# A change to a kernel

A Trainium2 kernel in raw Bass. Each change is traced through the code before it is run; then its result is given, and at the end why.

## The inputs

From the reference program:

~~~python
kernel_name = 'mk_seq_preln_d1_jaxref_r4_7b5705'
_drawn_inputs = setup_inputs
def setup_inputs(seed: int=0):
    np.random.seed(seed)
    _w = jnp.asarray
    def _L0_attn_setup():
        import jax, jax.numpy as jnp
        import numpy as np
        D_MODEL = 512
        N_HEADS = 32
        N_KV_HEADS = 8
        D_K = D_MODEL // N_HEADS
        REPS = N_HEADS // N_KV_HEADS
        B, S = (2, 512)
        key = jax.random.key(seed)
        ks = jax.random.split(key, 6)
        sd = 1.0 / np.sqrt(D_MODEL)
        return {'x': jax.random.normal(ks[0], (B, S, D_MODEL), jnp.float32), 'Wq': jax.random.normal(ks[1], (D_MODEL, N_HEADS * D_K), jnp.float32) * sd, 'bq': jnp.zeros((N_HEADS * D_K,), jnp.float32), 'Wk': jax.random.normal(ks[2], (D_MODEL, N_KV_HEADS * D_K), jnp.float32) * sd, 'bk': jnp.zeros((N_KV_HEADS * D_K,), jnp.float32), 'Wv': jax.random.normal(ks[3], (D_MODEL, N_KV_HEADS * D_K), jnp.float32) * sd, 'bv': jnp.zeros((N_KV_HEADS * D_K,), jnp.float32), 'Wo': jax.random.normal(ks[4], (N_HEADS * D_K, D_MODEL), jnp.float32) * sd, 'bo': jnp.zeros((D_MODEL,), jnp.float32)}
    _L0_attn_in = _L0_attn_setup()
    def _L0_ffn_setup():
        import jax, jax.numpy as jnp
        import numpy as np
        NUM_EXPERTS_PER_TOK = 2
        key = jax.random.key(seed)
        k1, k2, k3, k4 = jax.random.split(key, 4)
        B, S, D, O, E = (4, 512, 512, 512, 8)
        x = jax.random.normal(k1, (B, S, D), dtype=jnp.float32)
        gate_w = jax.random.normal(k2, (E, D), dtype=jnp.float32) * (1.0 / np.sqrt(D))
        expert_w = jax.random.normal(k3, (E, O, D), dtype=jnp.float32) * (1.0 / np.sqrt(D))
        expert_b = jax.random.normal(k4, (E, O), dtype=jnp.float32) * 0.01
        return {'x': x, 'gate_w': gate_w, 'expert_w': expert_w, 'expert_b': expert_b}
    _L0_ffn_in = _L0_ffn_setup()
    _d = {'L0_attn_x': _L0_attn_in['x'], 'L0_attn_Wq': _L0_attn_in['Wq'], 'L0_attn_bq': _L0_attn_in['bq'], 'L0_attn_Wk': _L0_attn_in['Wk'], 'L0_attn_bk': _L0_attn_in['bk'], 'L0_attn_Wv': _L0_attn_in['Wv'], 'L0_attn_bv': _L0_attn_in['bv'], 'L0_attn_Wo': _L0_attn_in['Wo'], 'L0_attn_bo': _L0_attn_in['bo'], 'L0_ffn_gate_w': _L0_ffn_in['gate_w'], 'L0_ffn_expert_w': _L0_ffn_in['expert_w'], 'L0_ffn_expert_b': _L0_ffn_in['expert_b']}
    _x0 = _d['L0_attn_x']
    _d['L0_attn_x'] = jax.random.normal(jax.random.fold_in(jax.random.key(seed), 1), (1, 2048, 512), dtype=_x0.dtype)
    del _x0
    return _d
def setup_inputs(seed=0):
    import zlib
    import numpy as np
    out = dict(_drawn_inputs(seed))
    spreads = {'L0_attn_bq': (0.0, 0.312),
     'L0_attn_bk': (0.0, 0.8),
     'L0_attn_bv': (0.0, 0.1),
     'L0_attn_bo': (0.0, 0.1)}
    factors = {'L0_ffn_expert_b': 8.0}
    for name, (base, spread) in spreads.items():
        noise = np.random.default_rng([zlib.crc32(name.encode()), seed]).standard_normal(out[name].shape)
        drawn = base * np.exp(spread * noise) if base else spread * noise
        out[name] = jnp.asarray(drawn.astype(out[name].dtype))
    for name, factor in factors.items():
        out[name] = (out[name] * factor).astype(out[name].dtype)
    return out
~~~

## The kernel

This version passes the check below. Parts that the changes do not touch are left out, as marked.

~~~python
from contextlib import ExitStack
import concourse.bass as bass
from concourse import mybir
ALU = mybir.AluOpType
ACT = mybir.ActivationFunctionType
AX = mybir.AxisListType
F32 = mybir.dt.float32
BF16 = mybir.dt.bfloat16
U32 = mybir.dt.uint32
F32R = mybir.dt.float32r
P = 128
EPS = 1e-5
def preln_attention_moe(nc, x, Wq, bq, Wk, bk, Wv, bv, Wo, bo, gate_w, expert_w, expert_b, out):
    _, T, D = x.shape
    E = gate_w.shape[1]
    KVD = Wk.shape[1]
    DK = 16
    G = KVD // DK
    REP = D // KVD
    KD = D // P
# ... lines 21 to 23 left out
    NKT = T // P
# ... lines 25 to 27 left out
    Q_PART = [0, 1, 2, 0, 1, 0]
    K_PART = [0, 0, 0, 1, 1, 2]
    NTERM = len(Q_PART)
    CROW = NTERM * DK
# ... lines 32 to 35 left out
    UNITS = NKT * REP
    SBANKS = [0, 1, 7]
    RING = [("score", u) for u in range(UNITS)]
    RING.insert(REP * 2 + 3, ("outputs", 0))
# ... lines 40 to 45 stand in the diff
    x_t = x.rearrange("a (n p) d -> p (a n) d", p=P)
    out_t = out.rearrange("a (n p) d -> p (a n) d", p=P)
    with ExitStack() as ctx:
        def sb(name, shape, dt=F32):
            return ctx.enter_context(nc.sbuf_tensor(name, shape, dt))
        def sem(name):
# ... lines 52 to 58 stand in the diff
        be_sb = sb("be_sb", [P, D])
        ident = sb("ident", [P, P])
# ... lines 61 to 66 stand in the diff
        rstd = sb("rstd", [P, TT])
        mv2 = sb("mv2", [P, NKT, 2])
        std2 = sb("std2", [P, NKT])
        rstd2 = sb("rstd2", [P, NKT])
# ... lines 71 to 74 left out
        negmax = sb("negmax", [REP * TT, P])
        shift = sb("shift", [REP * TT, 3, P], BF16)
# ... lines 77 to 91 stand in the diff
            made = []
            for turn in turns:
                with ExitStack() as stack:
                    made.append([stack.enter_context(nc.sbuf_tensor(name, shape, dt)) for name, shape, dt in turn])
            return made
# ... lines 97 to 105 stand in the diff
             ("arena_p", [P, 8192], F32),
# ... lines 107 to 119 stand in the diff
        xn = arena_p[:, 0:2048].rearrange("p (n d) -> p n d", d=D)
        xT = arena_p[:, 2048:4096].rearrange("p (k s) -> p k s", k=KD)
        wq_sb = arena_p[:, 4096:6144].rearrange("p (k n) -> p k n", k=KD)
        wk_sb = arena_p[:, 6144:6656].rearrange("p (k n) -> p k n", k=KD)
        wv_sb = arena_p[:, 6656:7168].rearrange("p (k n) -> p k n", k=KD)
# ... lines 125 to 131 left out
        x_ready = sem("x_ready")
        wa_dma = sem("wa_dma")
# ... lines 134 to 140 stand in the diff
        xn_ready = sem("xn_ready")
        t_full = sem("t_full")
# ... lines 143 to 177 left out
        we_split = sem("we_split")
        wlo_ready = sem("wlo_ready")
        elo_ready = sem("elo_ready")
        at_full = sem("at_full")
        at_hi = sem("at_hi")
        at_evac = sem("at_evac")
# ... lines 184 to 190 stand in the diff
        xt_full = sem("xt_full")
# ... lines 192 to 210 stand in the diff
        block = ctx.enter_context(nc.Block())
        @block.gpsimd
        def _(pool):
            pool.memset(ident[:, :], 0.0).then_inc(pool_step, 1)
# ... lines 215 to 232 stand in the diff
            pool.memset(k_st[CROW:SROW, 1:G, :], 1.0).then_inc(ones_ready, 1)
            pool.wait_ge(ones_ready, 2)
            pool.wait_ge(v_evac, 1 + NC)
            with pool.Fori(0, G) as g:
                pool.wait_ge(pv_done, PRING // REP + NKT * NC * g)
                pool.tensor_copy(v_cur[:, :, 0:DK], v_all[:, :, bass.ds(g * DK, DK)]).then_inc(v_ready, 1)
            pool.wait_ge(wc_dma, 16 * (4 + E))
            pool.wait_ge(s_full, UNITS * N)
            for c in range(NC):
                pool.dma_start(x2_all[:, c * TT:(c + 1) * TT, :], x_t[:, c * TT:(c + 1) * TT, :]).then_inc(xr_dma, 16)
                pool.wait_ge(xr_dma, 16 * (c + 1))
# ... lines 244 to 249 stand in the diff
                if c == 1:
                    sp.wait_ge(x_dma[0], 16)
                    sp.sem_inc(x_ready, 1)
                sp.dma_start(x_all[:, c * TT:(c + 1) * TT, :], x_t[:, c * TT:(c + 1) * TT, :]).then_inc(x_dma[c], 16)
            for c in range(1, NC):
                sp.wait_ge(x_dma[c], 16)
                sp.sem_inc(x_ready, 1)
            def wait_first(s, value):
                sp.wait_ge(s, value)
                sp.sem_inc(sp_passed, 1)
# ... lines 260 to 267 left out
            def load_keys(groups, done):
                for t in range(NTERM):
                    src = k_parts[K_PART[t]].rearrange("(g d) s -> d g s", d=DK)
                    sp.dma_start(k_st[t * DK:(t + 1) * DK, groups, :], src[:, groups, :]).then_inc(done, 16)
            def load_queries(j):
                g, qc, slot = j // NC, j % NC, j % SLOTS
                for t in range(NTERM):
                    src = q_parts[Q_PART[t]].rearrange("(f d) s -> d f s", d=DK)
# ... lines 276 to 311 left out
            def load_heads(c):
                src = heads_out[bass.ds(c, 1)].squeeze(0)
                sp.dma_start(at[:, bass.ds((c + 1) % 2, 1), :, :].squeeze(1),
                             src[:, :, 1:G + 1, :].rearrange("p t g f -> p t (g f)")).then_inc(at_dma, 16)
            sp.wait_ge(o_dma, 1 + 16 * (N - 2))
            sp.wait_ge(v_ready, G)
# ... lines 318 to 322 left out
            sp.wait_ge(o_dma, 1 + 16 * (N + 1))
            sp.wait_ge(at_dma, 16)
            load_heads(1)
            with sp.Fori(2, NC) as c:
# ... lines 327 to 334 stand in the diff
        def _(act):
            for s, n in ((t_evac, 2), (proj_evac, 5), (p_ready, 3)):
                act.sem_inc(s, n)
# ... lines 338 to 344 left out
            act.wait_ge(consts, 1)
# ... lines 346 to 377 left out
            with act.Fori(0, N) as i:
                for u in range(UNITS):
# ... lines 380 to 384 left out
                    act.activation(probs[:, u % PRING, :], bank[:, ring_bank(("score", u)), :],
                                   ACT.Exp, scale=SCALE).then_inc(p_ready, 1)
            copy_outputs(N)
            def hi(dst, src):
                return act.activation(dst, src, ACT.Copy)
            def expert_hi(e, dst):
                hi(dst, we_raw[:, bass.ds(e, 1), :, :].squeeze(1)).then_inc(we_split, 1)
            def attention_hi(c):
                for t in range(TT):
                    act.wait_ge(at_full, TT * c + t + 1)
                    hi(atT_hi[:, t % 2, :, :],
                       bank[:, 2 + t % 2, :].rearrange("p (k s) -> p k s", k=KD)).then_inc(at_hi, 1)
            act.wait_ge(pv_done, PRING // REP + NKT * N)
# ... lines 398 to 420 stand in the diff
            pe.wait_ge(consts, 4)
            def transpose_tile(n, src, ready, t):
                pe.wait_ge(ready, n[0])
                pe.wait_ge(t_evac, n[1])
                for k in range(KD):
                    mm = pe.transpose(bank[:, 6 + t % 2, k * P:(k + 1) * P], src[:, t, k * P:(k + 1) * P], ident[:, :])
                mm.then_inc(t_full, 1)
            with pe.Fori(0, NC) as c:
# ... lines 429 to 432 left out
                for u in range(5):
                    pe.wait_ge(proj_evac, 5 * c + u + 1)
                    for k in range(KD):
                        w = wk_sb[:, k, :] if u == 0 else wq_sb[:, k, (u - 1) * P:u * P]
                        mm = pe.matmul(bank[:, u, :], w, xT[:, k, :], start=(k == 0), stop=(k == KD - 1))
                    mm.then_inc(proj_full, 1)
                pe.wait_ge(v_evac, c + 1)
                for t in range(TT):
                    for k in range(KD):
                        mm = pe.matmul(bank[:, 5, t * KVD:(t + 1) * KVD], xT[:, k, t * P:(t + 1) * P],
                                       wv_sb[:, k, :], start=(k == 0), stop=(k == KD - 1))
                mm.then_inc(v_full, 1)
            def max_unit(j, m):
# ... lines 446 to 448 left out
                for q in range(2):
                    mm = pe.matmul(bank[:, 2 + 2 * (m % 2) + q, :], q_flat[0:CROW, bass.ds(qo, P)],
# ... lines 451 to 473 left out
            def value_product(i, kt):
                pe.wait_ge(p_ready, len(SBANKS) + UNITS * i + REP * (kt + 1))
                for h in range(REP):
                    mm = pe.matmul(bank[32 * h:32 * h + 32, 6, :], v_cur[:, kt, :],
# ... lines 478 to 480 left out
            def output_transpose(i):
# ... lines 482 to 486 left out
                for t in range(TT):
                    mm = pe.transpose(bank[:, B_OUT, t * P:(t + 1) * P], o_acc[:, t * P:(t + 1) * P], ident[:, :])
# ... lines 489 to 540 left out
            def product(out_, lhs, rhs, first=True, last=True):
                terms = [(lhs[0], rhs[0]), (lhs[1], rhs[0]), (lhs[0], rhs[1])]
                for q, (a, w) in enumerate(terms):
                    for k in range(KD):
                        mm = pe.matmul(out_, a(k), w(k), start=(q == 0 and k == 0), stop=(q == 2 and k == KD - 1))
                return mm
# ... lines 547 to 550 left out
            def transpose_attention(n, t, half):
                pe.wait_ge(at_evac, n + 1)
                for k in range(KD):
                    mm = pe.transpose(bank[:, 2 + t % 2, k * P:(k + 1) * P], at[:, half, t, k * P:(k + 1) * P], ident[:, :])
                mm.then_inc(at_full, 1)
            def attention_chunk(c, half, last):
                for t in range(TT):
                    if t < TT - 1:
                        transpose_attention(c * TT + t + 1, t + 1, half)
                    elif not last:
                        pe.wait_ge(at_dma, 16 * (c + 2))
                        transpose_attention(c * TT + TT, 0, 1 - half)
                    pe.wait_ge(at_evac, 2 + TT * c + t + 1)
                    pe.wait_ge(x2_ready, TT * c + t + 1)
                    product(bank[:, 4 + t % 2, :],
                            [lambda k: atT_hi[:, t % 2, k, :], lambda k: atT_lo[:, t % 2, k, :]],
                            [lambda k: wo_hi[:, k, :], lambda k: wo_lo[:, k, :]]).then_inc(wo_full, 1)
            pe.wait_ge(at_dma, 16)
# ... lines 569 to 629 stand in the diff
                    n[0] += 1
                    ins.then_inc(s, 1)
                    dve.wait_ge(s, base + n[0])
                    dve.sem_inc(dve_passed, 1)
                return link
            STEPS_N, STEPS_S = TT * 2 + 1, 5 * 2
            def normalise_chunk(c):
                link = chain(step_n, STEPS_N * c)
                dve.wait_ge(x_ready, c + 1)
                for t in range(TT):
                    link(dve.bn_stats(stats[:, t, :], x_all[:, bass.ds(c * TT + t, 1), :].squeeze(1)))
                for t in range(TT):
                    link(dve.bn_aggr(mv[:, t, :], stats[:, t, :]))
# ... lines 643 to 650 left out
            def split_chunk(c):
                link = chain(step_s, STEPS_S * c)
                for u in range(5):
                    dve.wait_ge(hi_ready, 5 * c + u + 1)
                    link(dve.tensor_tensor(qf[:, u, :], qf[:, u, :], parts[:, u, 0, :], ALU.subtract))
                    link(dve.tensor_copy(parts[:, u, 1, :], qf[:, u, :]))
                    dve.tensor_tensor(parts[:, u, 2, :], qf[:, u, :], parts[:, u, 1, :],
                                      ALU.subtract).then_inc(parts_ready, 1)
                dve.wait_ge(v_full, c + 1)
                dve.tensor_tensor(v_all[:, bass.ds(c * TT, TT), :], bank[:, 5, :].rearrange("p (t n) -> p t n", t=TT),
                                  bv_sb[:, :, :], ALU.add).then_inc(v_evac, 1)
            normalise_chunk(0)
            with dve.Fori(0, NC - 1) as c:
                normalise_chunk(c + 1)
                split_chunk(c)
            split_chunk(NC - 1)
# ... lines 667 to 673 stand in the diff
                               AX.X).then_inc(m_done, 1)
            def combine_max(j):
                dve.wait_ge(m_done, 2 + MUNITS * (j + 1))
                dve.reduce_max(max_q[:, :], max_kc[:, :].rearrange("p (r c) -> p r c", c=2),
                               AX.X).then_inc(maxq_ready, 1)
            def make_shift(j, part):
                base = 3 * j
                if part == 0:
                    dve.wait_ge(mT_full, j + 1)
                    dve.wait_ge(shift_dma, 1 + 48 * j)
                    dve.tensor_scalar(negmax[:, :], bank[0:REP * TT, B_MAX, 0:P], -1.0, None,
                                      ALU.mult).then_inc(neg_ready, 1)
# ... lines 686 to 732 left out
            def expert_lo(e, e_hi):
                dve.wait_ge(we_split, e + 1)
                dve.tensor_tensor(we_lo[:, bass.ds(e, 1), :, :].squeeze(1), we_raw[:, bass.ds(e, 1), :, :].squeeze(1), e_hi,
                                  ALU.subtract).then_inc(elo_ready, 1)
            def attention_lo(n, t):
                dve.wait_ge(at_hi, n + 1)
                dve.tensor_tensor(atT_lo[:, t % 2, :, :], bank[:, 2 + t % 2, :].rearrange("p (k s) -> p k s", k=KD),
                                  atT_hi[:, t % 2, :, :], ALU.subtract).then_inc(at_evac, 1)
            STEPS_C = TT * 2 + 1
            def attention_chunk(c, last):
                base = STEPS_C * c
                def passed(step):
                    dve.wait_ge(step_c, base + step)
                    dve.sem_inc(dve_passed, 1)
                for t in range(TT):
                    if not (last and t == TT - 1):
                        attention_lo(c * TT + t + 1, t + 1)
                    tile = x2_all[:, bass.ds(c * TT + t, 1), :].squeeze(1)
                    dve.wait_ge(wo_full, TT * c + t + 1)
# ... lines 752 to 758 stand in the diff
                    dve.wait_ge(x2_ready, 2 + TT * c + t + 1)
                    dve.sem_inc(dve_passed, 1)
# ... lines 761 to 764 left out
                dve.tensor_copy(mv2[:, bass.ds(c * TT, TT), :], mv[:, :, :]).then_inc(step_c, 1)
                passed(2 * TT + 1)
                dve.sem_inc(mv2_ready, 1)
            attention_lo(0, 0)
            with dve.Fori(0, NC - 1) as c:
# ... lines 770 to 772 left out
            dve.reciprocal(rstd2[:, :], std2[:, :]).then_inc(step_c, 1)
            dve.wait_ge(step_c, STEPS_C * NC + 1)
            def normalise_tile(n, b):
# ... lines 776 to 836 stand in the diff
    import numpy as np
    import concourse.bacc as bacc
# ... lines 839 to 841 left out
    for name in _INS:
# ... lines 843 to 845 left out
        if name == "L0_ffn_gate_w":
            a = a.T
        if name in ("L0_attn_bq", "L0_attn_bk"):
            a = a.reshape(-1, P).T
# ... lines 850 to 856 left out
~~~

## The check

Each version is built for the chip and then run in the instruction-level simulator with its race detector on. The run must end, and the outputs must be finite and agree with the reference within bounds. A version can fail by a data race, a semaphore race, a deadlock, NaN or inf, wrong values, a read of memory that it has not written, or a refusal by the build. The simulator fills memory that was never written with NaN and refuses most reads of bytes that still belong to an earlier tile. The race detector takes semaphore waits and drains, with what follows from them, as order. Queue order serves between TensorE's matmuls and transposes, except in the row-tile case below; on another engine it does not order a compute instruction's write after an earlier compute instruction's read, whatever the distance. It also counts as data races, when nothing orders them, two engines on one PSUM bank and 32-partition quadrant, reads included; two matmuls from different row tiles of one tiling mode into one bank and quadrant; and two Pool instructions in which different Q7 cores both read or both write the same 16 partitions, the cores being counted from each operand's start partition. A wait on an engine's compute instruction covers its earlier compute instructions. Most reads of SBUF or PSUM bytes last written under another tensor's name are refused, padding included.

## Change 1, to the kernel above

~~~diff
--- before.py
+++ after.py
@@ -40,6 +40,10 @@
     RING.insert(REP * 5 + 4, ("maxima", 0))
     assert len(RING) % len(SBANKS) == 0
     MUNITS = REP * TT * NKC // 2
+    NS = 2 * T // P + E - 1
+    SR = 4
+    slots_x = nc.dram_tensor("slots_x", [(NS + 1) * P, D], F32).ap()
+    slots_y = nc.dram_tensor("slots_y", [(NS + 1) * P, D], F32).ap()
     q_parts = nc.dram_tensor("q_parts", [3, D, T], BF16).ap()
     k_parts = nc.dram_tensor("k_parts", [3, KVD, T], BF16).ap()
     heads_out = nc.dram_tensor("heads_out", [NC, P, TT, G + 1, REP * DK], F32).ap()
@@ -52,7 +56,6 @@
             return ctx.enter_context(nc.semaphore(name))
         bank = ctx.enter_context(nc.psum_tensor("bank", [P, 8, CH], F32))
         v_cur = sb("v_cur", [P, NKT, 2 * DK])
-        wo_hi = sb("wo_hi", [P, KD, D], F32R)
         wg_sb = sb("wg_sb", [P, KD, E])
         wg_hi = sb("wg_hi", [P, KD, E], F32R)
         wg_lo = sb("wg_lo", [P, KD, E], F32R)
@@ -61,6 +64,13 @@
         bq_sb = sb("bq_sb", [P, KD])
         bk_sb = sb("bk_sb", [P, 1])
         bo_sb = sb("bo_sb", [P, D])
+        ones = sb("ones", [P, P])
+        before = sb("before", [P, P])
+        before_tile = sb("before_tile", [P, NKT + 1, E])
+        upto = sb("upto", [P, E, E])
+        rev = sb("rev", [P, NKT, E])
+        steps128 = sb("steps128", [P, E, NKT])
+        slot_no = sb("slot_no", [1, NS + 1, E])
         stats = sb("stats", [P, TT, 6])
         mv = sb("mv", [P, TT, 2])
         std = sb("std", [P, TT])
@@ -77,15 +87,10 @@
         o_acc = sb("o_acc", [P, CH])
         o_rec = sb("o_rec", [P, TT, REP, 1])
         o_norm = sb("o_norm", [P, TT, REP, DK])
-        iota_f = sb("iota_f", [P, E])
-        xn2 = sb("xn2", [P, 2, D])
-        logits = sb("logits", [P, 2, E])
-        top = sb("top", [P, 2, 8])
-        top_i = sb("top_i", [P, 2, 8], U32)
-        top_f = sb("top_f", [P, 2, 2])
-        g_exp = sb("g_exp", [P, 2, 3])
-        g_w = sb("g_w", [P, 2, 2])
-        g_tmp = sb("g_tmp", [P, 2, E])
+        gates = sb("gates", [P, NKT, E])
+        g_w = sb("g_w", [P, 2, NKT, 1])
+        slot_i = sb("slot_i", [P, 2, NKT], U32)
+        expert_i = sb("expert_i", [1, NS + 1], U32)
         g_pad = sb("g_pad", [P, 2, P])
         g_padT = sb("g_padT", [P, 2, P])
         def in_turn(*turns):
@@ -97,9 +102,29 @@
         with nc.sbuf_tensor("we_raw", [P, E, KD, D], F32) as we_raw:
             pass
         we_lo = sb("we_lo", [P, E, KD, D], F32R)
-        with nc.sbuf_tensor("wo_raw", [P, KD, D], F32) as wo_raw:
-            pass
-        wo_lo = sb("wo_lo", [P, KD, D], F32R)
+        ((wo_raw, wo_hi), (wo_lo,), (xn2, logits, logits2, pick, first, second, chosen, top, g_exp, totals, counts,
+                                     tiles_of, grid, grid8, slot_f, expert_cmp, expert_f)) = in_turn(
+            [("wo_raw", [P, KD, D], F32), ("wo_hi", [P, KD, D], F32R)],
+            [("wo_lo", [P, KD, D], F32R)],
+            [("xn2", [P, SR, D], F32),
+             ("logits", [P, NKT, E], F32),
+             ("logits2", [P, NKT, E], F32),
+             ("pick", [P, NKT, E], F32),
+             ("first", [P, NKT, E], F32),
+             ("second", [P, NKT, E], F32),
+             ("chosen", [P, NKT + 1, E], F32),
+             ("top", [P, 4, NKT, 1], F32),
+             ("g_exp", [P, 3, NKT, 1], F32),
+             ("totals", [P, P], F32),
+             ("counts", [P, E], F32),
+             ("tiles_of", [P, 3, E], F32),
+             ("grid", [P, E, NKT], F32),
+             ("grid8", [P, E, E], F32),
+             ("slot_f", [P, 2, NKT], F32),
+             ("expert_cmp", [1, NS + 1, E], F32),
+             ("expert_f", [1, NS + 1], F32)])
+        xs = sb("xs", [P, SR, D])
+        ys = sb("ys", [P, SR, D])
         (arena_q, arena_k, arena_p, v_all), = in_turn(
             [("arena_q", [P, 8192], F32),
              ("arena_k", [P, 8192], F32),
@@ -107,13 +132,10 @@
              ("v_all", [P, NKT, KVD], F32)])
         x2_all = sb("x2_all", [P, NKT, D])
         EA = 6
-        we_hi_a = sb("we_hi_a", [P, EA, KD, D], F32R)
-        (atT_hi, atT_lo, at), (we_hi_b, x2T_hi, x2T_lo) = in_turn(
-            [("atT_hi", [P, 2, KD, P], F32R), ("atT_lo", [P, 2, KD, P], F32R),
+        (early, atT_hi, atT_lo, at), (we_hi, x2T_hi, x2T_lo) = in_turn(
+            [("early", [P, EA, KD, D], F32R), ("atT_hi", [P, 2, KD, P], F32R), ("atT_lo", [P, 2, KD, P], F32R),
              ("at", [P, 2, TT, D], F32)],
-            [("we_hi_b", [P, E - EA, KD, D], F32R), ("x2T_hi", [P, 2, KD, P], F32R), ("x2T_lo", [P, 2, KD, P], F32R)])
-        def we_hi(e):
-            return we_hi_a[:, e, :, :] if e < EA else we_hi_b[:, e - EA, :, :]
+            [("we_hi", [P, E, KD, D], F32R), ("x2T_hi", [P, 2, KD, P], F32R), ("x2T_lo", [P, 2, KD, P], F32R)])
         x_all = arena_q[:, 0:8192].rearrange("p (n d) -> p n d", d=D)
         qf = arena_k[:, 1792:4352].rearrange("p (u s) -> p u s", u=5)
         parts = arena_k[:, 4352:8192].bitcast(BF16).rearrange("p (u a s) -> p u a s", u=5, a=3)
@@ -134,7 +156,7 @@
         wc_dma = sem("wc_dma")
         consts = sem("consts")
         ident_ready = sem("ident_ready")
-        iota_ready = sem("iota_ready")
+        eye_ready = sem("eye_ready")
         pool_step = sem("pool_step")
         mv_ready = sem("mv_ready")
         std_ready = sem("std_ready")
@@ -184,7 +206,6 @@
         wo_full = sem("wo_full")
         x2_ready = sem("x2_ready")
         step_c = sem("step_c")
-        step_g = sem("step_g")
         mv2_ready = sem("mv2_ready")
         std2_ready = sem("std2_ready")
         xn2_ready = sem("xn2_ready")
@@ -192,19 +213,32 @@
         xt_hi = sem("xt_hi")
         xt_evac = sem("xt_evac")
         gl_full = sem("gl_full")
-        gl_evac = sem("gl_evac")
+        step_g = sem("step_g")
         gd_ready = sem("gd_ready")
         ge_ready = sem("ge_ready")
+        chosen_ready = sem("chosen_ready")
+        tot_full = sem("tot_full")
+        tot_ready = sem("tot_ready")
+        rank_full = sem("rank_full")
+        slots_ready = sem("slots_ready")
+        expert_ready = sem("expert_ready")
+        zero_dma = sem("zero_dma")
+        sc_dma = [sem(f"sc_dma{b}") for b in range(SR)]
         gw_ready = sem("gw_ready")
         gT_full = sem("gT_full")
         gT_evac = sem("gT_evac")
+        bias_full = sem("bias_full")
+        bias_done = sem("bias_done")
+        xs_dma = [sem(f"xs_dma{b}") for b in range(SR)]
         y_full = sem("y_full")
-        y_done = sem("y_done")
+        y_evac = sem("y_evac")
+        ys_dma = [sem(f"ys_dma{b}") for b in range(SR)]
+        yt_dma = [sem(f"yt_dma{b}") for b in range(SR)]
+        sum1 = sem("sum1")
+        sum2 = sem("sum2")
         out_dma = sem("out_dma")
         sp_passed = sem("sp_passed")
         dve_passed = sem("dve_passed")
-        YU = E + 1
-        YR = 3
         def ring_bank(entry):
             return SBANKS[RING.index(entry) % len(SBANKS)]
         B_OUT, B_MAX = ring_bank(("outputs", 0)), ring_bank(("maxima", 0))
@@ -215,18 +249,36 @@
             pool.wait_ge(pool_step, 1)
             pool.affine_select(out=ident[:, :], in_=ident[:, :], compare_op=ALU.not_equal, fill=1.0,
                                base=0, pattern=[[-1, P]], channel_multiplier=1).then_inc(ident_ready, 1)
-            pool.iota(iota_f[:, :], [[1, E]], base=0, channel_multiplier=0,
-                      allow_small_or_imprecise_dtypes=True).then_inc(iota_ready, 1)
+            pool.memset(ones[:, :], 1.0).then_inc(pool_step, 1)
+            pool.memset(before[:, :], 1.0).then_inc(pool_step, 1)
+            pool.memset(upto[:, :, :], 1.0).then_inc(pool_step, 1)
+            pool.wait_ge(pool_step, 4)
+            pool.affine_select(out=before[:, :], in_=before[:, :], compare_op=ALU.is_gt, fill=0.0,
+                               base=0, pattern=[[1, P]], channel_multiplier=-1).then_inc(pool_step, 1)
+            pool.affine_select(out=upto[:, :, :], in_=upto[:, :, :], compare_op=ALU.is_ge, fill=0.0,
+                               base=0, pattern=[[1, E], [-1, E]], channel_multiplier=0).then_inc(pool_step, 1)
+            pool.iota(rev[:, :, :], [[0, NKT], [-1, E]], base=E, channel_multiplier=0,
+                      allow_small_or_imprecise_dtypes=True).then_inc(pool_step, 1)
+            pool.iota(steps128[:, :, :], [[0, E], [P, NKT]], base=0, channel_multiplier=0,
+                      allow_small_or_imprecise_dtypes=True).then_inc(pool_step, 1)
+            pool.iota(slot_no[:, :, :], [[1, NS + 1], [0, E]], base=0, channel_multiplier=0,
+                      allow_small_or_imprecise_dtypes=True).then_inc(pool_step, 1)
+            pool.wait_ge(eye_ready, 1)
+            pool.affine_select(out=before_tile[:, :, :], in_=before_tile[:, :, :], compare_op=ALU.is_gt, fill=0.0,
+                               base=0, pattern=[[E, NKT + 1], [0, E]], channel_multiplier=-1).then_inc(pool_step, 1)
             pool.dma_start(wo_raw[:, :, :], Wo.rearrange("(k p) n -> p k n", p=P)).then_inc(wc_dma, 16)
             pool.dma_start(wg_sb[:, :, :], gate_w.rearrange("(k p) n -> p k n", p=P)).then_inc(wc_dma, 16)
+            pool.wait_ge(pool_step, 10)
             pool.wait_ge(consts, 4)
+            for z in range(NS + 1):
+                pool.dma_start(slots_x[z * P:(z + 1) * P, :], be_sb[:, :]).then_inc(zero_dma, 16)
+            pool.wait_ge(zero_dma, 16 * (NS + 1))
             pool.dma_start(be_sb[0:E, :], expert_b).then_inc(wc_dma, 16)
             pool.dma_start(bo_sb[:, :], bo.partition_broadcast(P)).then_inc(wc_dma, 16)
             for e in range(E):
                 pool.dma_start(we_raw[:, e, :, :],
                                expert_w[e].rearrange("(k p) n -> p k n", p=P)).then_inc(wc_dma, 16)
             pool.wait_ge(ident_ready, 1)
-            pool.wait_ge(iota_ready, 1)
             pool.memset(k_st[CROW:SROW, 0, :], 1.0).then_inc(ones_ready, 1)
             pool.wait_ge(parts_stored, 1 + 16 * 5 * NC)
             pool.wait_ge(ones_ready, 1)
@@ -244,6 +296,21 @@
                 for t in range(TT):
                     tile = x2_all[:, c * TT + t, :]
                     pool.tensor_tensor(tile, tile, bo_sb[:, :], ALU.add).then_inc(xb_ready, 1)
+            pool.wait_ge(slots_ready, 1)
+            for n in range(NKT):
+                pool.wait_ge(xn2_ready, NKT + n + 1)
+                for a in range(2):
+                    pool.indirect_dma_start(slots_x, bass.IndirectOffsetOnAxis(ap=slot_i[:, a, n:n + 1], axis=0),
+                                            xn2[:, n % SR, :], None).then_inc(sc_dma[n % SR], 16)
+            for b in range(SR):
+                pool.wait_ge(ys_dma[b], 16 * (len(range(b, NS, SR)) + 1))
+            pool.wait_ge(xt_evac, 2 + NKT + NS)
+            for n in range(NKT):
+                pool.wait_ge(sum2, n + 1)
+                for a, buf in enumerate((xs, ys)):
+                    pool.indirect_dma_start(buf[:, n % SR, :], None, slots_y,
+                                            bass.IndirectOffsetOnAxis(ap=slot_i[:, a, n:n + 1],
+                                                                      axis=0)).then_inc(yt_dma[n % SR], 16)
         @block.sync
         def _(sp):
             for c in range(NC):
@@ -327,8 +394,27 @@
                 wait_first(at_full, TT * (c - 1))
                 wait_first(at_dma, 16 * c)
                 load_heads(c)
+            def load_slots(s, b):
+                sp.dma_start(xs[:, b, :], slots_x[bass.ds(s * P, P), :]).then_inc(xs_dma[b], 16)
+            def store_slots(s, b):
+                wait_first(y_evac, SR + s + 1)
+                sp.dma_start(slots_y[bass.ds(s * P, P), :], ys[:, b, :]).then_inc(ys_dma[b], 16)
+            for b in range(SR):
+                sp.wait_ge(sc_dma[b], 32 * (NKT // SR))
+            for b in range(SR):
+                load_slots(b, b)
+            with sp.Fori(0, (NS - SR) // SR) as m:
+                for b in range(SR):
+                    wait_first(xt_full, NKT + m * SR + b + 1)
+                    load_slots((m + 1) * SR + b, b)
+                    store_slots(m * SR + b, b)
+            for s in range((NS - SR) // SR * SR, NS):
+                if s + SR < NS:
+                    sp.wait_ge(xt_full, NKT + s + 1)
+                    load_slots(s + SR, s % SR)
+                store_slots(s, s % SR)
             with sp.Fori(0, NKT) as n:
-                wait_first(y_done, YR + YU * (n + 1))
+                wait_first(sum2, SR + n + 1)
                 sp.dma_start(out_t[:, bass.ds(n, 1), :], x2_all[:, bass.ds(n, 1), :]).then_inc(out_dma, 16)
             sp.wait_ge(out_dma, 16 * NKT)
         @block.scalar
@@ -398,23 +484,39 @@
             with act.Fori(0, NC - 1) as c:
                 attention_hi(c)
                 for q in range(2):
-                    expert_hi(2 * c + q, we_hi_a[:, bass.ds(2 * c + q, 1), :, :].squeeze(1))
+                    expert_hi(2 * c + q, early[:, bass.ds(2 * c + q, 1), :, :].squeeze(1))
             attention_hi(NC - 1)
             act.wait_ge(mv2_ready, NC)
             act.activation(std2[:, :], mv2[:, :, 1], ACT.Sqrt, bias=eps_sb[:, 0:1]).then_inc(std2_ready, 1)
             act.wait_ge(wo_full, NKT)
             for e in range(EA, E):
-                hi(we_hi(e), we_raw[:, e, :, :]).then_inc(we_split, 1)
-            def gate_tile(n, b):
-                act.wait_ge(xt_full, n + 1)
-                hi(x2T_hi[:, b, :, :], bank[:, 6, :].rearrange("p (k s) -> p k s", k=KD)).then_inc(xt_hi, 1)
-                act.wait_ge(gd_ready, n + 1)
-                act.activation(g_exp[:, b, 1:2], g_exp[:, b, 0:1], ACT.Exp).then_inc(ge_ready, 1)
-                act.wait_ge(gT_full, n + 1)
-                act.activation(g_padT[:, b, :], bank[:, 7, P:2 * P], ACT.Copy).then_inc(gT_evac, 1)
+                hi(we_hi[:, e, :, :], we_raw[:, e, :, :]).then_inc(we_split, 1)
+            def transposed_hi(q, b):
+                act.wait_ge(xt_full, q + 1)
+                hi(x2T_hi[:, b, :, :], bank[:, 5 + b, :].rearrange("p (k s) -> p k s", k=KD)).then_inc(xt_hi, 1)
+            def output_evac(s, b):
+                act.wait_ge(y_full, s + 1)
+                act.wait_ge(ys_dma[b], 16 * (s // SR + 1) if isinstance(s, int) else 16 * (s // SR) + 16)
+                act.activation(ys[:, b, :], bank[:, b, :], ACT.Copy).then_inc(y_evac, 1)
             with act.Fori(0, NKT // 2) as m:
                 for b in range(2):
-                    gate_tile(2 * m + b, b)
+                    transposed_hi(2 * m + b, b)
+            act.wait_ge(gd_ready, 1)
+            act.activation(g_exp[:, 1, :, :], g_exp[:, 0, :, :], ACT.Exp).then_inc(ge_ready, 1)
+            with act.Fori(0, NKT // 2) as m:
+                for b in range(2):
+                    act.wait_ge(gT_full, 2 * m + b + 1)
+                    act.activation(g_padT[:, b, :], bank[:, 7, b * P:(b + 1) * P], ACT.Copy).then_inc(gT_evac, 1)
+            def slot_step(s, b):
+                if not (isinstance(s, int) and s == NS - 1):
+                    transposed_hi(NKT + s + 1, (b + 1) % 2)
+                output_evac(s, b)
+            transposed_hi(NKT, 0)
+            with act.Fori(0, NS // SR) as m:
+                for b in range(SR):
+                    slot_step(m * SR + b, b)
+            for s in range(NS // SR * SR, NS):
+                slot_step(s, s % SR)
         @block.tensor
         def _(pe):
             pe.wait_ge(ident_ready, 1)
@@ -569,61 +671,77 @@
             transpose_attention(0, 0, 1)
             for c in range(NC):
                 attention_chunk(c, (c + 1) % 2, c == NC - 1)
-            def transpose_x(n, b):
-                pe.wait_ge(xn2_ready, n + 1)
+            def transpose_x(q, b, src):
+                pe.wait_ge(xt_evac, q + 1)
                 for k in range(KD):
-                    mm = pe.transpose(bank[:, 6, k * P:(k + 1) * P], xn2[:, b, k * P:(k + 1) * P], ident[:, :])
+                    mm = pe.transpose(bank[:, 5 + b, k * P:(k + 1) * P], src[:, k * P:(k + 1) * P], ident[:, :])
                 mm.then_inc(xt_full, 1)
             def halves(b):
                 return [lambda k: x2T_hi[:, b, k, :], lambda k: x2T_lo[:, b, k, :]]
-            def gate_logits(n, b):
-                pe.wait_ge(xt_evac, n + 1)
-                product(bank[:, 7, 0:E], halves(b),
-                        [lambda k: wg_hi[:, k, :], lambda k: wg_lo[:, k, :]]).then_inc(gl_full, 1)
-            def transpose_gate(n, b):
-                pe.wait_ge(gw_ready, n + 1)
-                pe.transpose(bank[:, 7, P:2 * P], g_pad[:, b, :], ident[:, :]).then_inc(gT_full, 1)
-            def expert(n, b, e):
-                pe.wait_ge(y_done, YU * n + e + 1)
-                product(bank[:, e % YR, :], halves(b),
-                        [lambda k: we_hi(e)[:, k, :], lambda k: we_lo[:, e, k, :]]).then_inc(y_full, 1)
-            def expert_tile(n, b, first, last):
-                nb = 1 - b
-                for e in range(E):
-                    if e == 1 and first:
-                        transpose_gate(0, 0)
-                    if e == (2 if first else 0) and not last:
-                        transpose_x(n + 1, nb)
-                    if e == 4 and not last:
-                        gate_logits(n + 1, nb)
-                    if e == 6 and not last:
-                        transpose_gate(n + 1, nb)
-                    if first:
-                        pe.wait_ge(elo_ready, e + 1)
-                    expert(n, b, e)
-                pe.wait_ge(gT_evac, n + 1)
-                pe.wait_ge(y_done, YU * n + E + 1)
-                pe.matmul(bank[:, E % YR, :], g_padT[:, b, :], be_sb[:, :], start=True, stop=True).then_inc(y_full, 1)
             pe.wait_ge(onorm_ready, N + 2)
-            transpose_x(0, 0)
-            gate_logits(0, 0)
-            expert_tile(0, 0, True, False)
-            expert_tile(1, 1, False, False)
-            with pe.Fori(1, NKT // 2 - 1) as m:
+            pe.wait_ge(x2_ready, 2 + NKT)
+            pe.wait_ge(xn2_ready, 1)
+            transpose_x(0, 0, xn2[:, 0, :])
+            for n in range(NKT):
+                if n < NKT - 1:
+                    pe.wait_ge(xn2_ready, n + 2)
+                    transpose_x(n + 1, (n + 1) % 2, xn2[:, (n + 1) % SR, :])
+                pe.wait_ge(xt_evac, 2 + n + 1)
+                mm = product(bank[:, 7, n * E:(n + 1) * E], halves(n % 2),
+                             [lambda k: wg_hi[:, k, :], lambda k: wg_lo[:, k, :]])
+            mm.then_inc(gl_full, 1)
+            pe.wait_ge(chosen_ready, 1)
+            pe.matmul(bank[:, 4, 256:256 + P], chosen[:, 0:NKT, :].rearrange("p n e -> p (n e)"), ones[:, :],
+                      start=True, stop=True).then_inc(tot_full, 1)
+            pe.wait_ge(tot_ready, 1)
+            pe.matmul(bank[:, 4, 0:P + E], before[:, :], chosen[:, :, :].rearrange("p n e -> p (n e)"),
+                      start=True, stop=False)
+            pe.matmul(bank[:, 4, 0:P + E], totals[:, :], before_tile[:, :, :].rearrange("p n e -> p (n e)"),
+                      start=False, stop=True).then_inc(rank_full, 1)
+            with pe.Fori(0, NKT // 2) as m:
                 for b in range(2):
-                    expert_tile(2 * m + b, b, False, False)
-            expert_tile(NKT - 2, 0, False, False)
-            expert_tile(NKT - 1, 1, False, True)
+                    n = 2 * m + b
+                    pe.wait_ge(gw_ready, n + 1)
+                    pe.transpose(bank[:, 7, b * P:(b + 1) * P], g_pad[:, b, :], ident[:, :]).then_inc(gT_full, 1)
+                    pe.wait_ge(gT_evac, n + 1)
+                    pe.wait_ge(bias_done, n + 1)
+                    pe.matmul(bank[:, b, :], g_padT[:, b, :], be_sb[:, :], start=True, stop=True).then_inc(bias_full, 1)
+            def transpose_slots(s, b):
+                pe.wait_ge(xs_dma[b], 16 * (s // SR + 1) if isinstance(s, int) else 16 * (s // SR) + 16)
+                transpose_x(NKT + s, b % 2, xs[:, b, :])
+            def slot_step(s, b):
+                expert = pe.value_load(expert_i[0:1, bass.ds(s, 1)], min_val=0, max_val=E - 1)
+                if not (isinstance(s, int) and s == NS - 1):
+                    transpose_slots(s + 1, (b + 1) % SR)
+                pe.wait_ge(xt_evac, 2 + NKT + s + 1)
+                pe.wait_ge(y_evac, s + 1)
+                product(bank[:, b, :], halves(b % 2),
+                        [lambda k: we_hi[:, bass.ds(expert, 1), k, :].squeeze(1),
+                         lambda k: we_lo[:, bass.ds(expert, 1), k, :].squeeze(1)]).then_inc(y_full, 1)
+            pe.wait_ge(elo_ready, E)
+            pe.wait_ge(expert_ready, 1)
+            pe.wait_ge(bias_done, 2 + NKT)
+            transpose_slots(0, 0)
+            with pe.Fori(0, NS // SR) as m:
+                for b in range(SR):
+                    slot_step(m * SR + b, b)
+            for s in range(NS // SR * SR, NS):
+                slot_step(s, s % SR)
         @block.vector
         def _(dve):
             for s, n in ((v_evac, 1), (parts_stored, 1), (pv_done, PRING // REP), (m_done, 2), (neg_ready, 1),
                          (shift_dma, 1), (onorm_ready, 1), (o_dma, 1), (x2_ready, 2),
-                         (at_evac, 2), (y_done, YR)):
+                         (at_evac, 2), (xt_evac, 2), (bias_done, 2), (y_evac, SR), (sum2, SR),
+                         *((ys_dma[b], 16) for b in range(SR))):
                 dve.sem_inc(s, n)
             dve.memset(eps_sb[:, :], EPS).then_inc(consts, 1)
             dve.memset(v_cur[:, :, DK:2 * DK], 1.0).then_inc(consts, 1)
             dve.memset(g_pad[:, :, :], 0.0).then_inc(consts, 1)
             dve.memset(be_sb[:, :], 0.0).then_inc(consts, 1)
+            dve.wait_ge(ident_ready, 1)
+            dve.reduce_sum(gates[:, 0, :], ident[:, :].rearrange("p (n e) -> p e n", e=E), AX.X).then_inc(consts, 1)
+            dve.wait_ge(consts, 5)
+            dve.tensor_copy(before_tile[:, :, :], gates[:, 0:1, :].to_broadcast([P, NKT + 1, E])).then_inc(eye_ready, 1)
             def chain(s, base):
                 n = [0]
                 def link(ins):
@@ -667,7 +785,6 @@
             dve.wait_ge(wo_split, 2)
             dve.tensor_tensor(wo_lo[:, :, :], wo_raw[:, :, :], wo_hi[:, :, :], ALU.subtract).then_inc(wlo_ready, 1)
             dve.tensor_tensor(wg_lo[:, :, :], wg_sb[:, :, :], wg_hi[:, :, :], ALU.subtract).then_inc(wlo_ready, 1)
-            dve.wait_ge(iota_ready, 1)
             def reduce_unit(j, m):
                 dve.wait_ge(m_full, MUNITS * j + m + 1)
                 dve.reduce_max(max_kc[:, m:m + 1], bank[:, 2 + 2 * (m % 2):4 + 2 * (m % 2), :].rearrange("p a s -> p (a s)"),
@@ -752,7 +869,7 @@
                     dve.wait_ge(xb_ready, TT * c + t + 1)
                     dve.tensor_tensor(tile, bank[:, 4 + t % 2, :], tile, ALU.add).then_inc(x2_ready, 1)
                     if t == 0:
-                        expert_lo(c, we_hi_a[:, bass.ds(c, 1), :, :].squeeze(1))
+                        expert_lo(c, early[:, bass.ds(c, 1), :, :].squeeze(1))
                     else:
                         passed(2 * t - 1)
                         dve.bn_aggr(mv[:, t - 1, :], stats[:, t - 1, :]).then_inc(step_c, 1)
@@ -776,61 +893,98 @@
                 dve.tensor_scalar(xn2[:, b, :], x2_all[:, bass.ds(n, 1), :].squeeze(1),
                                   mv2[:, bass.ds(n, 1), 0], rstd2[:, bass.ds(n, 1)],
                                   ALU.subtract, ALU.mult).then_inc(xn2_ready, 1)
-                dve.wait_ge(xt_hi, n + 1)
-                dve.tensor_tensor(x2T_lo[:, b, :, :], bank[:, 6, :].rearrange("p (k s) -> p k s", k=KD),
+            def transposed_lo(q, b):
+                dve.wait_ge(xt_hi, q + 1)
+                dve.tensor_tensor(x2T_lo[:, b, :, :], bank[:, 5 + b, :].rearrange("p (k s) -> p k s", k=KD),
                                   x2T_hi[:, b, :, :], ALU.subtract).then_inc(xt_evac, 1)
-            STEPS_G = 8
-            def gate_top2(n, b):
-                link = chain(step_g, STEPS_G * n)
-                dve.wait_ge(gl_full, n + 1)
-                link(dve.tensor_copy(logits[:, b, :], bank[:, 7, 0:E]))
-                link(dve.max(top[:, b, :], logits[:, b, :]))
-                link(dve.max_index(top_i[:, b, :], top[:, b, :], logits[:, b, :]))
-                dve.tensor_tensor(g_exp[:, b, 0:1], top[:, b, 1:2], top[:, b, 0:1], ALU.subtract).then_inc(gd_ready, 1)
-                link(dve.tensor_copy(top_f[:, b, :], top_i[:, b, 0:2]))
-                return link
-            def gate_weights(n, b, link):
-                dve.wait_ge(ge_ready, n + 1)
-                link(dve.tensor_scalar(g_exp[:, b, 2:3], g_exp[:, b, 1:2], 1.0, None, ALU.add))
-                link(dve.reciprocal(g_w[:, b, 0:1], g_exp[:, b, 2:3]))
-                link(dve.tensor_tensor(g_w[:, b, 1:2], g_exp[:, b, 1:2], g_w[:, b, 0:1], ALU.mult))
-                dve.tensor_scalar(g_tmp[:, b, :], iota_f[:, :], top_f[:, b, 1:2], g_w[:, b, 1:2],
-                                  ALU.is_equal, ALU.mult)
-                link(dve.tensor_scalar(g_pad[:, b, 0:E], iota_f[:, :], top_f[:, b, 0:1], g_w[:, b, 0:1],
-                                       ALU.is_equal, ALU.mult))
-                dve.tensor_tensor(g_pad[:, b, 0:E], g_pad[:, b, 0:E], g_tmp[:, b, :], ALU.add).then_inc(gw_ready, 1)
-            def add_expert(n, b, e):
+            for n in range(2):
+                normalise_tile(n, n)
+            with dve.Fori(0, NKT // SR) as m:
+                for b in range(SR):
+                    transposed_lo(SR * m + b, b % 2)
+                    if b < 2:
+                        normalise_tile(SR * m + b + 2, b + 2)
+                    else:
+                        normalise_tile((SR * m + b + 2) % NKT, b - 2)
+            link = chain(step_g, 0)
+            tok = [P, NKT, E]
+            dve.wait_ge(gl_full, 1)
+            link(dve.memset(chosen[:, NKT:NKT + 1, :], 0.0))
+            link(dve.tensor_copy(logits[:, :, :], bank[:, 7, 0:NKT * E].rearrange("p (n e) -> p n e", e=E)))
+            def choose(src, a, mask):
+                link(dve.reduce_max(top[:, 2 * a, :, :].squeeze(2), src[:, :, :], AX.X))
+                link(dve.tensor_tensor(pick[:, :, :], src[:, :, :], top[:, 2 * a, :, :].to_broadcast(tok), ALU.is_equal))
+                link(dve.tensor_tensor(pick[:, :, :], pick[:, :, :], rev[:, :, :], ALU.mult))
+                link(dve.reduce_max(top[:, 2 * a + 1, :, :].squeeze(2), pick[:, :, :], AX.X))
+                link(dve.tensor_tensor(mask[:, :, :], rev[:, :, :], top[:, 2 * a + 1, :, :].to_broadcast(tok),
+                                       ALU.is_equal))
+            choose(logits, 0, first)
+            link(dve.scalar_tensor_tensor(logits2[:, :, :], first[:, :, :], -3e38, logits[:, :, :], ALU.mult, ALU.add))
+            choose(logits2, 1, second)
+            dve.tensor_tensor(chosen[:, 0:NKT, :], first[:, :, :], second[:, :, :], ALU.add).then_inc(chosen_ready, 1)
+            dve.tensor_tensor(g_exp[:, 0, :, :], top[:, 2, :, :], top[:, 0, :, :], ALU.subtract).then_inc(gd_ready, 1)
+            dve.wait_ge(tot_full, 1)
+            dve.tensor_copy(totals[:, :], bank[:, 4, 256:256 + P]).then_inc(tot_ready, 1)
+            dve.wait_ge(ge_ready, 1)
+            link(dve.tensor_scalar(g_exp[:, 2, :, :], g_exp[:, 1, :, :], 1.0, None, ALU.add))
+            link(dve.reciprocal(g_w[:, 0, :, :], g_exp[:, 2, :, :]))
+            link(dve.tensor_tensor(g_w[:, 1, :, :], g_exp[:, 1, :, :], g_w[:, 0, :, :], ALU.mult))
+            dve.wait_ge(rank_full, 1)
+            link(dve.tensor_copy(counts[:, :], bank[:, 4, P:P + E]))
+            link(dve.tensor_tensor(grid[:, :, :], counts[:, :].unsqueeze(2).to_broadcast([P, E, NKT]), steps128[:, :, :],
+                                   ALU.is_gt))
+            link(dve.reduce_sum(tiles_of[:, 0, :], grid[:, :, :], AX.X))
+            link(dve.tensor_tensor(grid8[:, :, :], tiles_of[:, 0:1, :].to_broadcast([P, E, E]), upto[:, :, :], ALU.mult))
+            link(dve.reduce_sum(tiles_of[:, 1, :], grid8[:, :, :], AX.X))
+            link(dve.tensor_tensor(tiles_of[:, 2, :], tiles_of[:, 1, :], tiles_of[:, 0, :], ALU.subtract))
+            link(dve.tensor_scalar(tiles_of[:, 2, :], tiles_of[:, 2, :], float(P), None, ALU.mult))
+            link(dve.tensor_tensor(pick[:, :, :], bank[:, 4, 0:P].rearrange("p (n e) -> p n e", e=E),
+                                   tiles_of[:, 2:3, :].to_broadcast(tok), ALU.add))
+            link(dve.tensor_tensor(logits[:, :, :], pick[:, :, :], first[:, :, :], ALU.mult))
+            link(dve.tensor_tensor(logits2[:, :, :], pick[:, :, :], second[:, :, :], ALU.mult))
+            link(dve.reduce_sum(slot_f[:, 0, :], logits[:, :, :], AX.X))
+            link(dve.reduce_sum(slot_f[:, 1, :], logits2[:, :, :], AX.X))
+            dve.tensor_copy(slot_i[:, :, :], slot_f[:, :, :]).then_inc(slots_ready, 1)
+            link(dve.tensor_tensor(expert_cmp[:, :, :], tiles_of[0:1, 1:2, :].to_broadcast([1, NS + 1, E]),
+                                   slot_no[:, :, :], ALU.is_le))
+            link(dve.reduce_sum(expert_f[:, :], expert_cmp[:, :, :], AX.X))
+            link(dve.tensor_scalar(expert_f[:, :], expert_f[:, :], float(E - 1), None, ALU.min))
+            dve.tensor_copy(expert_i[:, :], expert_f[:, :]).then_inc(expert_ready, 1)
+            link(dve.tensor_tensor(first[:, :, :], first[:, :, :], g_w[:, 0, :, :].to_broadcast(tok), ALU.mult))
+            link(dve.tensor_tensor(second[:, :, :], second[:, :, :], g_w[:, 1, :, :].to_broadcast(tok), ALU.mult))
+            link(dve.tensor_tensor(gates[:, :, :], first[:, :, :], second[:, :, :], ALU.add))
+            def gate_columns(n, b):
+                dve.tensor_copy(g_pad[:, b, 0:E], gates[:, bass.ds(n, 1), :].squeeze(1)).then_inc(gw_ready, 1)
+            def add_bias(n, b):
                 tile = x2_all[:, bass.ds(n, 1), :].squeeze(1)
-                dve.wait_ge(y_full, YU * n + e + 1)
-                dve.wait_ge(y_done, YR + YU * n + e)
-                dve.scalar_tensor_tensor(tile, bank[:, e % YR, :], g_pad[:, b, e:e + 1], tile,
-                                         ALU.mult, ALU.add).then_inc(y_done, 1)
-            def expert_tile(n, b, first, last):
-                nb = 1 - b
-                dve.wait_ge(gw_ready, n + 1)
-                if not last:
-                    normalise_tile(n + 1, nb)
-                for e in range(E):
-                    if first and e < E - 4:
-                        expert_lo(e + 4, we_hi(e + 4))
-                    add_expert(n, b, e)
-                    if e == 3 and not last:
-                        link = gate_top2(n + 1, nb)
-                    if e == 4 and not last:
-                        gate_weights(n + 1, nb, link)
-                tile = x2_all[:, bass.ds(n, 1), :].squeeze(1)
-                dve.wait_ge(y_full, YU * n + E + 1)
-                dve.wait_ge(y_done, YR + YU * n + E)
-                dve.tensor_tensor(tile, bank[:, E % YR, :], tile, ALU.add).then_inc(y_done, 1)
-            normalise_tile(0, 0)
-            gate_weights(0, 0, gate_top2(0, 0))
-            expert_tile(0, 0, True, False)
-            expert_tile(1, 1, False, False)
-            with dve.Fori(1, NKT // 2 - 1) as m:
+                dve.wait_ge(bias_full, n + 1)
+                dve.tensor_tensor(tile, bank[:, b, :], tile, ALU.add).then_inc(bias_done, 1)
+            gate_columns(0, 0)
+            gate_columns(1, 1)
+            for n in range(NKT):
+                if n + 2 < NKT:
+                    if n + 2 >= SR:
+                        dve.wait_ge(sc_dma[(n + 2) % SR], 32 * ((n + 2) // SR))
+                        dve.sem_inc(dve_passed, 1)
+                    normalise_tile(n + 2, (n + 2) % SR)
+                add_bias(n, n % 2)
+                if n + 2 < NKT:
+                    gate_columns(n + 2, n % 2)
+                if n % 4 == 3:
+                    e = E // 2 + n // 4
+                    expert_lo(e, we_hi[:, e, :, :])
+            with dve.Fori(0, (NS - 1) // 2) as m:
                 for b in range(2):
-                    expert_tile(2 * m + b, b, False, False)
-            expert_tile(NKT - 2, 0, False, False)
-            expert_tile(NKT - 1, 1, False, True)
+                    transposed_lo(NKT + 2 * m + b, b)
+            transposed_lo(NKT + NS - 1, 0)
+            for n in range(NKT):
+                dve.wait_ge(yt_dma[n % SR], 32 * (n // SR + 1))
+                dve.wait_ge(bias_done, 2 + n + 1)
+                dve.scalar_tensor_tensor(x2_all[:, n, :], xs[:, n % SR, :], g_w[:, 0, n, :], x2_all[:, n, :],
+                                         ALU.mult, ALU.add).then_inc(sum1, 1)
+                dve.wait_ge(sum1, n + 1)
+                dve.scalar_tensor_tensor(x2_all[:, n, :], ys[:, n % SR, :], g_w[:, 1, n, :], x2_all[:, n, :],
+                                         ALU.mult, ALU.add).then_inc(sum2, 1)
 _INS = ["L0_attn_x", "L0_attn_Wq", "L0_attn_bq", "L0_attn_Wk", "L0_attn_bk", "L0_attn_Wv", "L0_attn_bv",
         "L0_attn_Wo", "L0_attn_bo", "L0_ffn_gate_w", "L0_ffn_expert_w", "L0_ffn_expert_b"]
 def kernel(**inputs):
~~~

### Trace

1. The hunks, in order.
- Constants: `NS = 2*T//P + E - 1` = 32+7 = 39, `SR = 4`, and DRAM `slots_x`, `slots_y` of 40*128 rows.
- Tiles: `wo_hi` leaves its own place. Helper tables `ones`, `before`, `before_tile`, `upto`, `rev`, `steps128`, `slot_no` are added, and the per-tile gate tiles become whole-sequence ones.
- Aliasing: `wo_raw/wo_hi`, `wo_lo` and the routing scratch become three turns. `xs`, `ys` follow them. `we_hi_a` becomes `early` in one turn, and `we_hi` with all 8 experts sits in the next.
- Semaphores: `eye_ready`, `sc_dma`, `xs_dma`, `ys_dma`, `yt_dma`, `bias_*`, `sum1/2` and others are added.
- Pool: tables, zero fill, scatter, gather. SP: slot loads and stores.
- Scalar: transposes into `x2T_hi`, output copies, and experts split into `early` and `we_hi`.
- Tensor: logits, ranks, bias, and slot products with a loaded expert index.
- Vector: routing arithmetic, bias add, final sums.

2. Tables. `pool_step` counts ident 1, ones/before/upto 4, two selects 6, three iotas 9, `before_tile` 10, so `wait_ge(pool_step, 10)` has ten producers. Does waiting on `eye_ready` lock Pool against Vector? Vector waits only on `ident_ready`, whose producer stands earlier on Pool, and on its own `consts`. `gates[:,0,:]` sums `ident` so that p%8==e, and the select keeps 8n-p>0, meaning tile p//8 < n. That is the wanted prefix mask, and no cycle forms.

3. Zero fill. `be_sb` is memset as the fourth `consts` increment and Pool waits for 4. Forty DMAs read it, then `wait_ge(zero_dma, 16*(NS+1))` stands before `expert_b` overwrites rows 0..7. The copies are therefore complete before both that overwrite and any scatter.

4. First alias group. `in_turn` leaves each `ExitStack` before the next turn, so the space is free again when it returns and `xs`, `ys` land on it. Turn 1 is 8192+8192 bytes, `wo_lo` covers `wo_raw`, and `xn2` (4*512*4 = 8192) covers `wo_lo`. The remaining scratch is 5*512+544+256+192+512+32+96+512+256+128+1280+160 = 6528 bytes, which stays inside the 8192 of `wo_hi`, before small padding. So `xs` lies on `xn2` and `ys` on the scratch.
- `wo_lo` and `wo_hi` are last read by the products counted in `wo_full`. Vector waits through 16 before `normalise_tile`.
- `xs` is first loaded after SP waits `sc_dma[b] >= 32*4` on all four, which are the last reads of `xn2`.
- `ys` is first written after `y_full` 1. PE's product follows `wait_ge(bias_done, 2 + NKT)`, after Vector's last use of `first`, `second` and `g_exp`.
Each new name is fully written before it is read. This group is sound.

5. Transposes and banks. `transpose_x(q, b)` writes bank 5+b after `xt_evac >= q+1`, seeded 2. For q=0 and 1 it passes at once, but bank 5 held attention products: `pe.wait_ge(x2_ready, 2 + NKT)` covers their reads. For q=2, value 3 means Vector finished q=0. Bank 7 collects 16 groups of 8 logits columns. Each `start` clears bits and not data, as the Trainium skill's PSUM page says, and the groups run one after another, so the finished columns stay.

6. Rank matmuls. Totals go to bank 4 columns 256..383 and are copied before `tot_ready`. PE then writes columns 0..135, two matmuls in one group. Column block 16 of `chosen` is memset to 0 and takes the full counts. Vector reads after `rank_full`, and no later instruction writes bank 4. No collision.

7. Routing values. `rev` is 8..1, so the maximum of equal*rev picks the lowest expert on a tie. The second choice uses first*-3e38+logits, which is finite. Slot starts are 128*(inclusive minus own tiles). At most 39 tiles can arise, so gathers stay below row 39*128, and all 39 tiles of `slots_y` are stored.

8. Slot loop counts. For s=0 PE needs `xs_dma[0] >= 16` and `y_evac >= 1`, seeded 4. For s=4, `xs_dma[0] >= 32`, and SP issued that load after `xt_full >= 17`. `y_evac >= 5` means bank 0 was copied. For the last, s=38, `ys_dma[2]` ends at 16*11 = 176, which is Pool's wait for b=2; b=3 has nine stores and waits 160. SP's loop runs (39-4)//4 = 8 trips, then s=32..38. The increments meet the waits.

9. Gather. Pool waits for all `ys_dma` totals and `xt_evac >= 2+16+39` = 57, the final count, before reusing `xs`, `ys`. `sum2` is seeded 4, so n=4 needs tile 0 summed. Each tile puts 32 on `yt_dma[n % SR]`, and the Vector wait is the full total. Reuse is ordered.

10. Second alias group. Turn one is `early` 6*8192 = 48 KiB, `atT_hi` 4, `atT_lo` 4, `at` 16: 72 KiB. Turn two is `we_hi` 64 KiB, `x2T_hi` 4, `x2T_lo` 4: also 72. Hence `we_hi[:, 0..5]` has exactly the bytes of `early[:, 0..5]`. Who writes those bytes under the name `we_hi`?
- Scalar in the attention loop, c=0,1,2: `expert_hi(2 * c + q, early[:, ...])` writes experts 0..5 under `early`.
- Scalar later: `for e in range(EA, E): hi(we_hi[:, e, :, :], we_raw[:, e, :, :])` writes only 6 and 7.
- Vector only reads the hi halves.
So experts 0..5 are never written as `we_hi`.

11. The reads. `expert_lo(c, early[...])` handles experts 0..3 under the writing name. In the bias loop, n=3 gives e = 4+0 = 4: `expert_lo(e, we_hi[:, e, :, :])` reads expert 4, whose bytes Scalar last wrote as `early`. At n=7 the same holds for expert 5. Could the values be right? They would be, since layout and offsets agree, but the check refuses most reads of "bytes last written under another tensor's name". PE's `we_hi[:, bass.ds(expert, 1), k, :]` would meet the same refusal for experts 0..5. The old code kept `we_hi_a` outside the turns under one name, and the diff drops that.

12. Could `we_raw`/`we_lo` show this to be allowed? No: there Vector reads `we_raw` under its DMA-written name and writes `we_lo` afresh. No left-out part stands between the two Scalar loops, both printed in the diff.

13. Ranking. Ordering, counts and arithmetic close. The `early`/`we_hi` rename is met on every schedule, first at Vector's `expert_lo(4, ...)` after bias tile 3, well before an output is stored. A build refusal over register expressions is only a remote possibility. The forecast is a refused read of bytes still belonging to another tensor.

Verdict before the run: it reads memory that it has not written, or goes out of bounds (chance of passing: 7 in 100).

### Result

The version read memory that it had not written, or went out of bounds.

~~~text
RuntimeError: Attempt to read data for sbuf tensor we_hi (id: 77) accessed memory that's potentially conflicting with
  - early (line 100, 
~~~

## Trying a fix

Steps 10 and 11 found it: the message's `we_hi` (id 77) is what Vector reads in `expert_lo(4, ...)`, and the conflicting `early` is Scalar's name for those bytes; the message is cut after that. Experts 0 to 5 must be written and read as `we_hi`, with `early` left as spacer.

~~~diff
--- before.py
+++ after.py
@@ -485,5 +485,5 @@
                 attention_hi(c)
                 for q in range(2):
-                    expert_hi(2 * c + q, early[:, bass.ds(2 * c + q, 1), :, :].squeeze(1))
+                    expert_hi(2 * c + q, we_hi[:, bass.ds(2 * c + q, 1), :, :].squeeze(1))
             attention_hi(NC - 1)
             act.wait_ge(mv2_ready, NC)
@@ -870,5 +870,5 @@
                     dve.tensor_tensor(tile, bank[:, 4 + t % 2, :], tile, ALU.add).then_inc(x2_ready, 1)
                     if t == 0:
-                        expert_lo(c, early[:, bass.ds(c, 1), :, :].squeeze(1))
+                        expert_lo(c, we_hi[:, bass.ds(c, 1), :, :].squeeze(1))
                     else:
                         passed(2 * t - 1)
~~~

Every access to the six early experts now uses `we_hi`, and the addresses and space total stay as they were. Experts 6 and 7 still wait for `wo_full` at NKT, so the attention tiles keep their bytes until their last readers finish. The existing `we_raw`/`we_lo` pair also hands over expert by expert, which supports byte-wise ownership. The remaining risk is a later fault in the indexed slot products, scatter, gather or rounding; the traced counts close, so a pass is likelier. Chance of passing: 79 in 100.

The patched version passed the check.

The patched version passed, so byte ownership passes expert by expert in the simulator; it was not run on a chip. The patch only quiets the check: the same instructions reach the same addresses with the same values and waits, and `early` remains as a spacer. It gives up no overlap and no part of the change. Both edits ran together, so neither is proven alone. The printed code shows no other access to `early`.

## Why change 1 failed

The deciding rule is the check's own: most reads of SBUF or PSUM bytes last written under another tensor's name are refused. It goes by name, so equal offsets and right values do not satisfy it.

By the code only the checker objects: the bytes and the `we_split` wait were already right. The kernel before the change had `we_hi_a` outside the turns, under one name from write to read.

The trace in hindsight. Steps 10 and 11 decided it, and they hold. The recounts agree: 10 increments of `pool_step`, 6528 bytes of scratch, `ys_dma[2]` up to 176, `xt_evac` up to 57. The trace's own remark in step 11 that the values would be right fits the repair, which keeps the layout and changes only the name. The failing run stopped early and by itself settled nothing about the slot loops and gathers. The patched version leaves them as change 1 wrote them and passes, so they hold under the check.

To carry over. When a change moves a buffer into turns that share space, list for each slice the name it is last written under and the name it is read under.
